# A change to a kernel

A Trainium2 kernel in Tile for eight cores. Each change is traced through the code before it is run; then its result is given, and at the end why.

## The inputs

From the reference program:

~~~python
kernel_name = 'mk_adj_resnorm_d1_adj_r2_2c1de7'
_drawn_inputs = setup_float32
def setup_float32(seed: int=0):
    np.random.seed(seed)
    _w = jnp.asarray
    def _rec_inputs():
        import jax
        import jax.numpy as jnp
        _gk = jax.random.key(0)
        x = -0.000929 + 1 * jax.random.normal(jax.random.fold_in(_gk, 1), (8192, 128), jnp.float32)
        _a = jax.random.bernoulli(jax.random.fold_in(_gk, 2), 0.000244141, (8192, 8192))
        _a = jnp.logical_or(_a, jnp.eye(8192, dtype=bool))
        _af = _a.astype(jnp.float32)
        _af = _af * jax.random.uniform(jax.random.fold_in(_gk, 3), (8192, 8192), jnp.float32, 0.05, 1)
        adj = _af
        return (x, adj)
    x, adj = _rec_inputs()
    def _L0_gnn_setup():
        import jax, jax.numpy as jnp
        import numpy as np
        N = 4096
        F_IN = 128
        F_OUT = 128
        key = jax.random.key(0)
        k1, k2, k3, k4 = jax.random.split(key, 4)
        x = jax.random.normal(k1, (N, F_IN), dtype=jnp.float32)
        adjacency = jax.random.uniform(k2, (N, N), dtype=jnp.float32)
        W = jax.random.normal(k3, (F_OUT, F_IN), dtype=jnp.float32) * (1.0 / np.sqrt(F_IN))
        b = jax.random.normal(k4, (F_OUT,), dtype=jnp.float32) * 0.01
        return {'x': x, 'adjacency': adjacency, 'W': W, 'b': b}
    _L0_gnn_all = _L0_gnn_setup()
    _L0_gnn_in = {k: v for k, v in _L0_gnn_all.items() if k in ('W', 'b')}
    del _L0_gnn_all
    return {'x': x, 'adj': adj, 'L0_gnn_W': _L0_gnn_in['W'], 'L0_gnn_b': _L0_gnn_in['b']}
def setup_float32(seed=0):
    import zlib
    import numpy as np
    out = dict(_drawn_inputs(seed))
    spreads = {}
    factors = {'L0_gnn_b': 6.437}
    for name, (base, spread) in spreads.items():
        noise = np.random.default_rng([zlib.crc32(name.encode()), seed]).standard_normal(out[name].shape)
        drawn = base * np.exp(spread * noise) if base else spread * noise
        out[name] = jnp.asarray(drawn.astype(out[name].dtype))
    for name, factor in factors.items():
        out[name] = (out[name] * factor).astype(out[name].dtype)
    return out
def setup_inputs():
    return {k: jnp.asarray(v).astype(jnp.bfloat16) for k, v in setup_float32(0).items()}
~~~

## The kernel

This version passes the check below.

~~~python
import concourse.bass as bass
from concourse import mybir
from concourse.masks import make_identity
F32 = mybir.dt.float32
BF = mybir.dt.bfloat16
ALU = mybir.AluOpType
ACTF = mybir.ActivationFunctionType
ET = mybir.EngineType
AX = mybir.AxisListType.X
def input_shard_spec():
    return {"adj": (("core_a", "core_b", "hbm"), None)}
def kernel(tc, ins, outs):
    nc = tc.nc
    adj, x, w, b = ins["adj"], ins["x"], ins["L0_gnn_W"], ins["L0_gnn_b"]
    out = outs[0]
    GROUPS = [list(range(8))]
    NT = 8
    with tc.sbuf_pool(name="const", bufs=1) as const, tc.sbuf_pool(
        name="big", bufs=1
    ) as big, tc.tile_pool(name="ps", bufs=1, space=bass.MemoryType.PSUM) as ps, tc.manual_schedule(
        engines={ET.PE, ET.DVE, ET.Activation, ET.Pool}
    ):
        xn = big.tile([128, 32, 2, 128], BF, name="xn", tag="at7")
        wn = const.tile([128, 128], BF, name="wn")
        nc.scalar.dma_start(out=wn[:], in_=w[:, :])
        bt = const.tile([128, 128], BF, name="bt")
        nc.scalar.dma_start(out=bt[:], in_=b[None, :].to_broadcast([128, 128]))
        pid = nc.scalar.partition_id()
        xo = const.tile([128, 8, 128], BF, name="xo")
        nc.scalar.dma_start(
            out=xo[:].rearrange("p (u b) f -> p u b f", u=4),
            in_=x[bass.ds(pid * 1024, 1024), :].rearrange("(u p b) f -> p u b f", u=4, b=2),
        )
        av = adj[:, :].rearrange("(u h i r b) (p g c) -> u b h g p r i c", u=4, h=2, i=2, b=2, g=4, p=2)
        xv = x[:, :].rearrange("(p g v k c b) f -> v p g c k (b f)", p=2, g=4, v=2, k=8, b=2)
        nat = {}
        def load_x(v):
            for p in range(2):
                for g in range(4):
                    nc.sync.dma_start(
                        out=xn[g * 32 : (g + 1) * 32, p * 16 + v * 8 : p * 16 + v * 8 + 8].rearrange(
                            "c k b f -> c k (b f)"
                        ),
                        in_=xv[v, p, g],
                    )
        def load_a(t):
            for h in range(2):
                an = big.tile([128, 2, 2048], BF, name=f"an{t}_{h}", tag="nat", bufs=4)
                for g in range(4):
                    for p in range(2):
                        nc.sync.dma_start(
                            out=an[g * 32 : (g + 1) * 32, :, p * 1024 : (p + 1) * 1024],
                            in_=av[t // 2, t % 2, h, g, p],
                        )
                nat[t, h] = an
        load_x(0)
        load_a(0)
        load_a(1)
        load_x(1)
        for t in range(2, NT):
            load_a(t)
        idf = const.tile([128, 128], F32, name="idf")
        make_identity(nc, idf[:])
        idb = const.tile([128, 128], BF, name="idb")
        nc.vector.tensor_copy(idb[:], idf[:])
        sel = const.tile([128, 4, 32], F32, name="sel")
        nc.vector.tensor_copy(sel[:, 0, :], idf[:, 0:32])
        for g in range(1, 4):
            nc.vector.tensor_tensor(
                out=sel[:, 0, :], in0=sel[:, 0, :], in1=idf[:, g * 32 : (g + 1) * 32], op=ALU.add
            )
        for i in range(1, 4):
            nc.vector.tensor_copy(sel[:, i, :], sel[:, 0, :])
        imask = const.tile([128, 4], F32, name="imask")
        nc.vector.tensor_reduce(out=imask[:], in_=idf[:].rearrange("p (i r) -> p i r", r=32), axis=AX, op=ALU.add)
        onec = const.tile([128, 1], BF, name="onec")
        nc.vector.memset(onec[:], 1.0)
        epsc = const.tile([128, 1], F32, name="epsc")
        nc.vector.memset(epsc[:], 1e-5)
        warm = const.tile([128, 1], F32, name="warm")
        nc.scalar.activation(out=warm[:], in_=epsc[:], func=ACTF.Sqrt)
        S = big.tile([128, 32, 2, 128], BF, name="S")
        Sv = S[:].rearrange("p k b f -> p (k b) f")
        xnv = xn[:].rearrange("p k b f -> p (k b) f")
        So = const.tile([128, 8, 128], F32, name="So")
        AT = [big.tile([128, 32, 128], F32, name=f"at{t}", tag=f"at{t}") for t in range(NT)]
        atb = [a[:].bitcast(BF).rearrange("p k (i b) -> p k i b", b=2) for a in AT]
        recv = [const.tile([4, 8, 32], F32, name=f"recv{t}") for t in range(NT)]
        sq = [const.tile([4, 32], F32, name=f"sq{t}") for t in range(NT)]
        dT = [const.tile([128, 8], F32, name=f"dT{t}") for t in range(NT)]
        part = [const.tile([128, 4], F32, name=f"part{t}") for t in range(NT)]
        degc = const.tile([128, 8], F32, name="degc")
        dinvc = const.tile([128, 8], F32, name="dinvc")
        junkA = const.tile([128, 2048], BF, name="junkA")
        junkD = const.tile([128, 1024], BF, name="junkD")
        Y = {}
        def y_bank(h):
            Y[h] = ps.tile([128, 2, 128], F32, name=f"Yt{h}", tag=f"Y{h}", padded_shape=[128, 4, 128])
        wT = const.tile([128, 128], BF, name="wT")
        tp_n = [0]
        def s_stage(blocks):
            tps = {}
            def head(n):
                tp = ps.tile([128, 8, 128], BF, name="tp", tag=f"Y{2 + tp_n[0] % 2}")
                tp_n[0] += 1
                for q in range(8):
                    nc.tensor.transpose(tp[:, q, :], blocks[n][0][:, q, :], idb[:])
                tps[n] = tp
            head(0)
            for n, (_, dst) in enumerate(blocks):
                if n + 1 < len(blocks):
                    head(n + 1)
                xt = const.tile([128, 8, 128], BF, name="xt", bufs=2)
                nc.scalar.copy(
                    xt[:].rearrange("p a f -> p (a f)").bitcast(F32),
                    tps[n][:].rearrange("p a f -> p (a f)").bitcast(F32),
                )
                for h in range(2):
                    sp = ps.tile([128, 4, 128], F32, name="sp", tag="st", bufs=2)
                    for q in range(4):
                        nc.tensor.matmul(
                            sp[:, q, :], lhsT=xt[:, h * 4 + q, :], rhs=wT[:],
                            start=q == 0, stop=q == 3, skip_group_check=True,
                        )
                    nc.vector.tensor_tensor(
                        out=dst[:, h * 4 : h * 4 + 4], in0=sp[:],
                        in1=bt[:].unsqueeze(1).to_broadcast([128, 4, 128]), op=ALU.add,
                    )
        first = [True] * 4
        def main(t, s, last=False):
            u, bb = s // 2, s % 2
            for n in range(8):
                par, i = n // 4, n % 4
                kblk = par * 16 + u * 4 + i
                nc.tensor.matmul(
                    Y[t // 2][:, t % 2, :], lhsT=atb[t][:, kblk, :, bb], rhs=S[:, kblk, bb, :],
                    start=first[t // 2], stop=last and n == 7, skip_group_check=True,
                )
                first[t // 2] = False
        def transposes(t, ii):
            for i in ii:
                src = nat[t, i // 2][:].bitcast(F32)[:, i % 2, :]
                nc.vector.transpose(
                    AT[t][:, :, i * 32 : (i + 1) * 32], src.rearrange("p (k c) -> p k c", c=32)
                )
        def rs_dve(t, i):
            a = nat[t, i // 2]
            nc.vector.scalar_tensor_tensor(
                out=junkD[:], in0=a[:, i % 2, 0:1024], scalar=1.0, in1=a[:, i % 2, 1024:2048],
                op0=ALU.mult, op1=ALU.add, accum_out=part[t][:, i : i + 1],
            )
        def rs_act(t, i):
            nc.scalar.activation(
                out=junkA[:], in_=nat[t, i // 2][:, i % 2, :], func=ACTF.Copy, accum_out=part[t][:, i : i + 1]
            )
        def rs_pe(t):
            rc = ps.tile([128, 1], F32, name="rc", tag="sm", bufs=2)
            for k in range(64):
                nc.tensor.matmul(
                    rc[:], lhsT=atb[t][:, k // 2, :, k % 2], rhs=onec[:], start=k == 0, stop=k == 63
                )
            nc.scalar.copy(degc[:, t : t + 1], rc[:])
            nc.scalar.activation(out=part[t][:], in_=imask[:], func=ACTF.Copy, scale=degc[:, t : t + 1])
        def exchange(t):
            rp = ps.tile([4, 32], F32, name="rp", tag="sm", bufs=2)
            nc.tensor.matmul(rp[:], lhsT=part[t][:], rhs=sel[:, 0, :], start=True, stop=True)
            nc.scalar.activation(out=sq[t][:], in_=rp[:], func=ACTF.Sqrt, bias=1.0)
            cc.remote_dma_broadcast_einops(
                recv[t][:], sq[t][:], remote_sem=cc.sems[t], repeat="R p f -> S p R f"
            )
            cc.wait_inc(cc.sems[t], 16, acquire=[recv[t][:]])
        def own_deg(t):
            cp = ps.tile([128, 4], F32, name="cp", tag="sm", bufs=2)
            nc.tensor.matmul(cp[:], lhsT=sel[:].rearrange("p i r -> p (i r)"), rhs=part[t][:], start=True, stop=True)
            junk4 = const.tile([128, 4], F32, name="junk4", bufs=2)
            nc.vector.scalar_tensor_tensor(
                out=junk4[:], in0=cp[:], scalar=1.0, in1=imask[:], op0=ALU.mult, op1=ALU.mult,
                accum_out=degc[:, t : t + 1],
            )
        def dinv_cols(s):
            dp = ps.tile([128, 8], F32, name="dp", tag="sm", bufs=2)
            for par in range(2):
                src = recv[s][:, par * 4 : par * 4 + 4, :].rearrange("i g r -> i (g r)")
                nc.tensor.transpose(dp[:, par * 4 : par * 4 + 4], src, idf[0:4, 0:4])
            nc.vector.reciprocal(dT[s][:], dp[:])
        def scale(s):
            u, bb = s // 2, s % 2
            for par in range(2):
                k0 = par * 16 + u * 4
                if s < 7:
                    nc.gpsimd.tensor_tensor(
                        out=S[:, k0 : k0 + 4, bb, :], in0=S[:, k0 : k0 + 4, bb, :],
                        in1=dT[s][:, par * 4 : par * 4 + 4].unsqueeze(2).to_broadcast([128, 4, 128]),
                        op=ALU.mult,
                    )
                else:
                    for i in range(4):
                        nc.vector.tensor_scalar(
                            out=S[:, k0 + i, bb, :], in0=S[:, k0 + i, bb, :],
                            scalar1=dT[s][:, par * 4 + i : par * 4 + i + 1], scalar2=None, op0=ALU.mult,
                        )
        def s_block(u):
            r = []
            for par in range(2):
                k = (par * 16 + u * 4) * 2
                r.append((xnv[:, k : k + 8], Sv[:, k : k + 8]))
            return r
        def rowsums(t, h):
            if t == 0:
                return
            if t == 1:
                rs_act(t, 2 * h)
                rs_act(t, 2 * h + 1)
            elif h == 0:
                rs_act(t, 0)
                rs_dve(t, 1)
            elif t == NT - 1:
                rs_act(t, 2)
                rs_dve(t, 3)
            else:
                rs_act(t, 2)
                rs_act(t, 3)
        with tc.collective(replica_groups=GROUPS, shared_outs=[r[:] for r in recv], sems=NT) as cc:
            tp = ps.tile([128, 8, 128], BF, name="tp", tag="st", bufs=2)
            nc.tensor.transpose(tp[:, 0, :], wn[:], idb[:])
            nc.vector.tensor_copy(wT[:], tp[:, 0, :])
            s_stage(s_block(0) + s_block(1))
            transposes(0, (0, 1, 2, 3))
            rs_pe(0)
            for t in range(NT):
                if t < 2:
                    y_bank(t)
                if t == 4:
                    y_bank(2)
                    y_bank(3)
                units = [(i, t - 1) for i in range(t)] + [(t, s) for s in range(t)]
                if t == 0:
                    exchange(0)
                if t < NT - 1:
                    rowsums(t + 1, 0)
                    transposes(t + 1, (0, 1))
                if t == 1:
                    s_stage([(xo[:], So[:])])
                if t in (2, 3):
                    s_stage(s_block(t))
                cut = min(6, len(units))
                for un in units[:cut]:
                    main(*un)
                dinv_cols(t)
                scale(t)
                if t:
                    own_deg(t)
                if t < NT - 1:
                    rowsums(t + 1, 1)
                    transposes(t + 1, (2, 3))
                tail = units[cut:]
                for un in tail[: len(tail) - 1]:
                    main(*un)
                if t < NT - 1:
                    exchange(t + 1)
                for un in tail[len(tail) - 1 :]:
                    main(*un)
            nc.scalar.activation(out=dinvc[:], in_=degc[:], func=ACTF.Sqrt, bias=1.0)
            nc.vector.reciprocal(dinvc[:], dinvc[:])
            dinv2 = const.tile([128, 8], F32, name="dinv2")
            nc.vector.tensor_tensor(out=dinv2[:], in0=dinvc[:], in1=dinvc[:], op=ALU.mult)
            for t in range(NT):
                nc.vector.scalar_tensor_tensor(
                    out=So[:, t, :], in0=So[:, t, :], scalar=dinv2[:, t : t + 1], in1=xo[:, t, :],
                    op0=ALU.mult, op1=ALU.add,
                )
        ga = [big.tile([128, 8, 512], BF, name=f"ga{h}", tag="nat", bufs=4) for h in range(2)]
        ov = out[:, :].rearrange("(R u p b) f -> p R u (b f)", R=8, u=4, b=2)
        sums = const.tile([128, 8], F32, name="sums")
        nmean = const.tile([128, 8], F32, name="nmean")
        ssq = const.tile([128, 8], F32, name="ssq")
        rstd = const.tile([128, 8], F32, name="rstd")
        yo = const.tile([128, 8, 128], BF, name="yo")
        junkE = const.tile([128, 128], F32, name="junkE")
        with tc.collective(replica_groups=GROUPS, shared_outs=[g[:] for g in ga], sems=4) as cc2:
            for u in range(4):
                q = slice(2 * u, 2 * u + 2)
                for t in (2 * u, 2 * u + 1):
                    main(t, NT - 1, last=True)
                    nc.vector.scalar_tensor_tensor(
                        out=So[:, t, :], in0=Y[t // 2][:, t % 2, :], scalar=dinvc[:, t : t + 1], in1=So[:, t, :],
                        op0=ALU.mult, op1=ALU.add, accum_out=sums[:, t : t + 1],
                    )
                nc.vector.tensor_scalar(
                    out=nmean[:, q], in0=sums[:, q], scalar1=-1.0 / 128, scalar2=None, op0=ALU.mult
                )
                for t in (2 * u, 2 * u + 1):
                    nc.scalar.activation(
                        out=junkE[:], in_=So[:, t, :], func=ACTF.Square, bias=nmean[:, t : t + 1],
                        accum_out=ssq[:, t : t + 1],
                    )
                nc.scalar.activation(
                    out=rstd[:, q], in_=ssq[:, q], func=ACTF.Sqrt, scale=1.0 / 128, bias=epsc[:]
                )
                nc.vector.reciprocal(rstd[:, q], rstd[:, q])
                for t in (2 * u, 2 * u + 1):
                    nc.vector.tensor_scalar(
                        out=yo[:, t, :], in0=So[:, t, :], scalar1=nmean[:, t : t + 1], scalar2=rstd[:, t : t + 1],
                        op0=ALU.add, op1=ALU.mult,
                    )
                dst = ga[u // 2][:].rearrange("p R (v q) -> p R v q", v=2)[:, :, u % 2, :]
                cc2.remote_dma_broadcast_einops(
                    dst, yo[:, q, :].rearrange("p t f -> p (t f)"), remote_sem=cc2.sems[u], repeat="R p f -> S p R f"
                )
                cc2.wait_inc(cc2.sems[u], 16, acquire=[dst])
                nc.sync.dma_start(out=ov[:, :, u, :], in_=dst)
~~~

## The check

Each version is built for the chip and then run in the instruction-level simulator with its race detector on. The run must end, and the outputs must be finite and agree with the reference within bounds. A version can fail by a data race, a semaphore race, a deadlock, NaN or inf, wrong values, a read of memory that it has not written, or a refusal by the build. The simulator fills memory that was never written with NaN and refuses most reads of bytes that still belong to an earlier tile. Tile gives a tile its slot at its first write; tiles of one tag take their slots in the order in which the code first writes them, while other ready work may be reordered; a deadlock over slots is found when the kernel is built.

## Change 1, to the kernel above

~~~diff
--- before.py
+++ after.py
@@ -15,6 +15,7 @@
     out = outs[0]
     GROUPS = [list(range(8))]
     NT = 8
+    DVE_ROWS = {1: (1,), 2: (1,), 3: (1, 3), 4: (1,), 5: (1, 3), 6: (1,), 7: (1, 3)}
     with tc.sbuf_pool(name="const", bufs=1) as const, tc.sbuf_pool(
         name="big", bufs=1
     ) as big, tc.tile_pool(name="ps", bufs=1, space=bass.MemoryType.PSUM) as ps, tc.manual_schedule(
@@ -31,34 +32,21 @@
             out=xo[:].rearrange("p (u b) f -> p u b f", u=4),
             in_=x[bass.ds(pid * 1024, 1024), :].rearrange("(u p b) f -> p u b f", u=4, b=2),
         )
-        av = adj[:, :].rearrange("(u h i r b) (p g c) -> u b h g p r i c", u=4, h=2, i=2, b=2, g=4, p=2)
-        xv = x[:, :].rearrange("(p g v k c b) f -> v p g c k (b f)", p=2, g=4, v=2, k=8, b=2)
+        av = adj[:, :].rearrange("(u h i r b) (g c) -> u b h g r i c", u=4, h=2, i=2, b=2, g=4)
+        xv = x[:, :].rearrange("(R v k c b) f -> v R c k (b f)", R=8, v=2, k=16, b=2)
+        for v in range(2):
+            for R in range(8):
+                nc.sync.dma_start(
+                    out=xn[R * 16 : (R + 1) * 16, v * 16 : (v + 1) * 16].rearrange("c k b f -> c k (b f)"),
+                    in_=xv[v, R],
+                )
         nat = {}
-        def load_x(v):
-            for p in range(2):
-                for g in range(4):
-                    nc.sync.dma_start(
-                        out=xn[g * 32 : (g + 1) * 32, p * 16 + v * 8 : p * 16 + v * 8 + 8].rearrange(
-                            "c k b f -> c k (b f)"
-                        ),
-                        in_=xv[v, p, g],
-                    )
-        def load_a(t):
+        for t in range(NT):
             for h in range(2):
                 an = big.tile([128, 2, 2048], BF, name=f"an{t}_{h}", tag="nat", bufs=4)
                 for g in range(4):
-                    for p in range(2):
-                        nc.sync.dma_start(
-                            out=an[g * 32 : (g + 1) * 32, :, p * 1024 : (p + 1) * 1024],
-                            in_=av[t // 2, t % 2, h, g, p],
-                        )
+                    nc.sync.dma_start(out=an[g * 32 : (g + 1) * 32], in_=av[t // 2, t % 2, h, g])
                 nat[t, h] = an
-        load_x(0)
-        load_a(0)
-        load_a(1)
-        load_x(1)
-        for t in range(2, NT):
-            load_a(t)
         idf = const.tile([128, 128], F32, name="idf")
         make_identity(nc, idf[:])
         idb = const.tile([128, 128], BF, name="idb")
@@ -85,88 +73,94 @@
         So = const.tile([128, 8, 128], F32, name="So")
         AT = [big.tile([128, 32, 128], F32, name=f"at{t}", tag=f"at{t}") for t in range(NT)]
         atb = [a[:].bitcast(BF).rearrange("p k (i b) -> p k i b", b=2) for a in AT]
-        recv = [const.tile([4, 8, 32], F32, name=f"recv{t}") for t in range(NT)]
-        sq = [const.tile([4, 32], F32, name=f"sq{t}") for t in range(NT)]
+        recv = [const.tile([128, 8], F32, name=f"recv{t}") for t in range(NT)]
         dT = [const.tile([128, 8], F32, name=f"dT{t}") for t in range(NT)]
+        dinv2 = const.tile([128, 8], F32, name="dinv2")
+        sq = [const.tile([16, 8], F32, name=f"sq{t}") for t in range(NT)]
         part = [const.tile([128, 4], F32, name=f"part{t}") for t in range(NT)]
-        degc = const.tile([128, 8], F32, name="degc")
+        deg1 = const.tile([128, 8], F32, name="deg1")
         dinvc = const.tile([128, 8], F32, name="dinvc")
         junkA = const.tile([128, 2048], BF, name="junkA")
         junkD = const.tile([128, 1024], BF, name="junkD")
+        wT = const.tile([128, 128], BF, name="wT")
         Y = {}
         def y_bank(h):
             Y[h] = ps.tile([128, 2, 128], F32, name=f"Yt{h}", tag=f"Y{h}", padded_shape=[128, 4, 128])
-        wT = const.tile([128, 128], BF, name="wT")
-        tp_n = [0]
         def s_stage(blocks):
             tps = {}
             def head(n):
-                tp = ps.tile([128, 8, 128], BF, name="tp", tag=f"Y{2 + tp_n[0] % 2}")
-                tp_n[0] += 1
+                tps[n] = ps.tile([128, 8, 128], BF, name="tp", tag=f"Y{n % 2}")
                 for q in range(8):
-                    nc.tensor.transpose(tp[:, q, :], blocks[n][0][:, q, :], idb[:])
-                tps[n] = tp
+                    nc.tensor.transpose(tps[n][:, q, :], blocks[n][0][:, q, :], idb[:])
             head(0)
             for n, (_, dst) in enumerate(blocks):
                 if n + 1 < len(blocks):
                     head(n + 1)
                 xt = const.tile([128, 8, 128], BF, name="xt", bufs=2)
-                nc.scalar.copy(
+                nc.vector.tensor_copy(
                     xt[:].rearrange("p a f -> p (a f)").bitcast(F32),
                     tps[n][:].rearrange("p a f -> p (a f)").bitcast(F32),
                 )
                 for h in range(2):
-                    sp = ps.tile([128, 4, 128], F32, name="sp", tag="st", bufs=2)
+                    sp = ps.tile([128, 4, 128], F32, name="sp", tag=f"Y{2 + h}")
                     for q in range(4):
                         nc.tensor.matmul(
                             sp[:, q, :], lhsT=xt[:, h * 4 + q, :], rhs=wT[:],
                             start=q == 0, stop=q == 3, skip_group_check=True,
                         )
-                    nc.vector.tensor_tensor(
-                        out=dst[:, h * 4 : h * 4 + 4], in0=sp[:],
+                    st = const.tile([128, 4, 128], F32, name="st", bufs=2)
+                    nc.scalar.copy(st[:], sp[:])
+                    nc.gpsimd.tensor_tensor(
+                        out=dst[:, h * 4 : h * 4 + 4], in0=st[:],
                         in1=bt[:].unsqueeze(1).to_broadcast([128, 4, 128]), op=ALU.add,
                     )
         first = [True] * 4
         def main(t, s, last=False):
             u, bb = s // 2, s % 2
             for n in range(8):
-                par, i = n // 4, n % 4
-                kblk = par * 16 + u * 4 + i
                 nc.tensor.matmul(
-                    Y[t // 2][:, t % 2, :], lhsT=atb[t][:, kblk, :, bb], rhs=S[:, kblk, bb, :],
+                    Y[t // 2][:, t % 2, :], lhsT=atb[t][:, 8 * u + n, :, bb], rhs=S[:, 8 * u + n, bb, :],
                     start=first[t // 2], stop=last and n == 7, skip_group_check=True,
                 )
                 first[t // 2] = False
-        def transposes(t, ii):
-            for i in ii:
-                src = nat[t, i // 2][:].bitcast(F32)[:, i % 2, :]
+        def transposes(t, h):
+            for i in (2 * h, 2 * h + 1):
+                src = nat[t, h][:].bitcast(F32)[:, i % 2, :]
                 nc.vector.transpose(
-                    AT[t][:, :, i * 32 : (i + 1) * 32], src.rearrange("p (k c) -> p k c", c=32)
-                )
-        def rs_dve(t, i):
-            a = nat[t, i // 2]
-            nc.vector.scalar_tensor_tensor(
-                out=junkD[:], in0=a[:, i % 2, 0:1024], scalar=1.0, in1=a[:, i % 2, 1024:2048],
-                op0=ALU.mult, op1=ALU.add, accum_out=part[t][:, i : i + 1],
-            )
-        def rs_act(t, i):
-            nc.scalar.activation(
-                out=junkA[:], in_=nat[t, i // 2][:, i % 2, :], func=ACTF.Copy, accum_out=part[t][:, i : i + 1]
-            )
+                    AT[t][:, :, i * 32 : (i + 1) * 32].rearrange("p k (a c) -> p k a c", a=2),
+                    src.rearrange("p (a k c) -> p k a c", a=2, c=16),
+                )
+        def rowsums(t, h):
+            if t == 0:
+                return
+            a = nat[t, h]
+            for i in (2 * h, 2 * h + 1):
+                acc = part[t][:, i : i + 1]
+                if i in DVE_ROWS[t]:
+                    nc.vector.scalar_tensor_tensor(
+                        out=junkD[:], in0=a[:, i % 2, 0:1024], scalar=1.0, in1=a[:, i % 2, 1024:2048],
+                        op0=ALU.mult, op1=ALU.add, accum_out=acc,
+                    )
+                else:
+                    nc.scalar.activation(out=junkA[:], in_=a[:, i % 2, :], func=ACTF.Copy, accum_out=acc)
         def rs_pe(t):
             rc = ps.tile([128, 1], F32, name="rc", tag="sm", bufs=2)
             for k in range(64):
                 nc.tensor.matmul(
                     rc[:], lhsT=atb[t][:, k // 2, :, k % 2], rhs=onec[:], start=k == 0, stop=k == 63
                 )
-            nc.scalar.copy(degc[:, t : t + 1], rc[:])
-            nc.scalar.activation(out=part[t][:], in_=imask[:], func=ACTF.Copy, scale=degc[:, t : t + 1])
+            dc = const.tile([128, 1], F32, name="dc")
+            nc.scalar.copy(dc[:], rc[:])
+            nc.scalar.activation(out=part[t][:], in_=imask[:], func=ACTF.Copy, scale=dc[:])
         def exchange(t):
-            rp = ps.tile([4, 32], F32, name="rp", tag="sm", bufs=2)
-            nc.tensor.matmul(rp[:], lhsT=part[t][:], rhs=sel[:, 0, :], start=True, stop=True)
-            nc.scalar.activation(out=sq[t][:], in_=rp[:], func=ACTF.Sqrt, bias=1.0)
+            rp = ps.tile([16, 4, 2], F32, name="rp", tag="sm", bufs=2)
+            for hh in range(2):
+                nc.tensor.matmul(
+                    rp[:, :, hh], lhsT=sel[:, 0, hh * 16 : hh * 16 + 16], rhs=part[t][:], start=True, stop=True
+                )
+            nc.scalar.activation(out=sq[t][:], in_=rp[:].rearrange("p a b -> p (a b)"), func=ACTF.Copy)
             cc.remote_dma_broadcast_einops(
-                recv[t][:], sq[t][:], remote_sem=cc.sems[t], repeat="R p f -> S p R f"
+                recv[t][:], sq[t][:], remote_sem=cc.sems[t], repeat="R p f -> S (R p) f"
             )
             cc.wait_inc(cc.sems[t], 16, acquire=[recv[t][:]])
         def own_deg(t):
@@ -174,101 +168,64 @@
             nc.tensor.matmul(cp[:], lhsT=sel[:].rearrange("p i r -> p (i r)"), rhs=part[t][:], start=True, stop=True)
             junk4 = const.tile([128, 4], F32, name="junk4", bufs=2)
             nc.vector.scalar_tensor_tensor(
-                out=junk4[:], in0=cp[:], scalar=1.0, in1=imask[:], op0=ALU.mult, op1=ALU.mult,
-                accum_out=degc[:, t : t + 1],
-            )
-        def dinv_cols(s):
-            dp = ps.tile([128, 8], F32, name="dp", tag="sm", bufs=2)
-            for par in range(2):
-                src = recv[s][:, par * 4 : par * 4 + 4, :].rearrange("i g r -> i (g r)")
-                nc.tensor.transpose(dp[:, par * 4 : par * 4 + 4], src, idf[0:4, 0:4])
-            nc.vector.reciprocal(dT[s][:], dp[:])
+                out=junk4[:], in0=cp[:], scalar=1.0, in1=imask[:], op0=ALU.add, op1=ALU.mult,
+                accum_out=deg1[:, t : t + 1],
+            )
+        def own_term(t):
+            c = slice(t, t + 1)
+            nc.gpsimd.tensor_scalar(out=dinvc[:, c], in0=deg1[:, c], scalar1=-0.5, scalar2=None, op0=ALU.pow)
+            nc.gpsimd.tensor_tensor(out=dinv2[:, c], in0=dinvc[:, c], in1=dinvc[:, c], op=ALU.mult)
+            nc.gpsimd.scalar_tensor_tensor(
+                out=So[:, t, :], in0=So[:, t, :], scalar=dinv2[:, c], in1=xo[:, t, :], op0=ALU.mult, op1=ALU.add
+            )
         def scale(s):
             u, bb = s // 2, s % 2
-            for par in range(2):
-                k0 = par * 16 + u * 4
-                if s < 7:
+            eng = nc.gpsimd if s < NT - 1 else nc.vector
+            eng.tensor_scalar(
+                out=dT[s][:], in0=recv[s][:], scalar1=1.0, scalar2=-0.5, op0=ALU.add, op1=ALU.pow
+            )
+            if s < NT - 1:
+                for k in (0, 4):
+                    sl = S[:, 8 * u + k : 8 * u + k + 4, bb, :]
                     nc.gpsimd.tensor_tensor(
-                        out=S[:, k0 : k0 + 4, bb, :], in0=S[:, k0 : k0 + 4, bb, :],
-                        in1=dT[s][:, par * 4 : par * 4 + 4].unsqueeze(2).to_broadcast([128, 4, 128]),
+                        out=sl, in0=sl, in1=dT[s][:, k : k + 4].unsqueeze(2).to_broadcast([128, 4, 128]),
                         op=ALU.mult,
                     )
-                else:
-                    for i in range(4):
-                        nc.vector.tensor_scalar(
-                            out=S[:, k0 + i, bb, :], in0=S[:, k0 + i, bb, :],
-                            scalar1=dT[s][:, par * 4 + i : par * 4 + i + 1], scalar2=None, op0=ALU.mult,
-                        )
-        def s_block(u):
-            r = []
-            for par in range(2):
-                k = (par * 16 + u * 4) * 2
-                r.append((xnv[:, k : k + 8], Sv[:, k : k + 8]))
-            return r
-        def rowsums(t, h):
-            if t == 0:
-                return
-            if t == 1:
-                rs_act(t, 2 * h)
-                rs_act(t, 2 * h + 1)
-            elif h == 0:
-                rs_act(t, 0)
-                rs_dve(t, 1)
-            elif t == NT - 1:
-                rs_act(t, 2)
-                rs_dve(t, 3)
             else:
-                rs_act(t, 2)
-                rs_act(t, 3)
+                for k in range(8):
+                    sl = S[:, 8 * u + k, bb, :]
+                    nc.vector.tensor_scalar(
+                        out=sl, in0=sl, scalar1=dT[s][:, k : k + 1], scalar2=None, op0=ALU.mult
+                    )
         with tc.collective(replica_groups=GROUPS, shared_outs=[r[:] for r in recv], sems=NT) as cc:
-            tp = ps.tile([128, 8, 128], BF, name="tp", tag="st", bufs=2)
+            tp = ps.tile([128, 8, 128], BF, name="tp", tag="Y0")
             nc.tensor.transpose(tp[:, 0, :], wn[:], idb[:])
             nc.vector.tensor_copy(wT[:], tp[:, 0, :])
-            s_stage(s_block(0) + s_block(1))
-            transposes(0, (0, 1, 2, 3))
+            blocks = [(xnv[:, n * 8 : n * 8 + 8], Sv[:, n * 8 : n * 8 + 8]) for n in range(8)]
+            s_stage(blocks + [(xo[:], So[:])])
+            for h in range(4):
+                y_bank(h)
+            transposes(0, 0)
+            transposes(0, 1)
             rs_pe(0)
+            exchange(0)
             for t in range(NT):
-                if t < 2:
-                    y_bank(t)
-                if t == 4:
-                    y_bank(2)
-                    y_bank(3)
                 units = [(i, t - 1) for i in range(t)] + [(t, s) for s in range(t)]
-                if t == 0:
-                    exchange(0)
+                scale(t)
                 if t < NT - 1:
                     rowsums(t + 1, 0)
-                    transposes(t + 1, (0, 1))
-                if t == 1:
-                    s_stage([(xo[:], So[:])])
-                if t in (2, 3):
-                    s_stage(s_block(t))
-                cut = min(6, len(units))
-                for un in units[:cut]:
-                    main(*un)
-                dinv_cols(t)
-                scale(t)
-                if t:
-                    own_deg(t)
+                    transposes(t + 1, 0)
+                own_deg(t)
+                own_term(t)
                 if t < NT - 1:
                     rowsums(t + 1, 1)
-                    transposes(t + 1, (2, 3))
-                tail = units[cut:]
-                for un in tail[: len(tail) - 1]:
+                    transposes(t + 1, 1)
+                for un in units[:-1]:
                     main(*un)
                 if t < NT - 1:
                     exchange(t + 1)
-                for un in tail[len(tail) - 1 :]:
+                for un in units[-1:]:
                     main(*un)
-            nc.scalar.activation(out=dinvc[:], in_=degc[:], func=ACTF.Sqrt, bias=1.0)
-            nc.vector.reciprocal(dinvc[:], dinvc[:])
-            dinv2 = const.tile([128, 8], F32, name="dinv2")
-            nc.vector.tensor_tensor(out=dinv2[:], in0=dinvc[:], in1=dinvc[:], op=ALU.mult)
-            for t in range(NT):
-                nc.vector.scalar_tensor_tensor(
-                    out=So[:, t, :], in0=So[:, t, :], scalar=dinv2[:, t : t + 1], in1=xo[:, t, :],
-                    op0=ALU.mult, op1=ALU.add,
-                )
         ga = [big.tile([128, 8, 512], BF, name=f"ga{h}", tag="nat", bufs=4) for h in range(2)]
         ov = out[:, :].rearrange("(R u p b) f -> p R u (b f)", R=8, u=4, b=2)
         sums = const.tile([128, 8], F32, name="sums")
@@ -282,8 +239,9 @@
                 q = slice(2 * u, 2 * u + 2)
                 for t in (2 * u, 2 * u + 1):
                     main(t, NT - 1, last=True)
+                for t in (2 * u, 2 * u + 1):
                     nc.vector.scalar_tensor_tensor(
-                        out=So[:, t, :], in0=Y[t // 2][:, t % 2, :], scalar=dinvc[:, t : t + 1], in1=So[:, t, :],
+                        out=So[:, t, :], in0=Y[u][:, t % 2, :], scalar=dinvc[:, t : t + 1], in1=So[:, t, :],
                         op0=ALU.mult, op1=ALU.add, accum_out=sums[:, t : t + 1],
                     )
                 nc.vector.tensor_scalar(
~~~

### Trace

1. Hunks in order.
 - `DVE_ROWS` is added.
 - `av` and `xv` are regrouped. x arrives in 16 DMAs ahead of adj, and each `an` takes 4 DMAs.
 - `recv` becomes [128, 8], `sq` [16, 8]. `dinv2` moves up and `degc` becomes `deg1`.
 - `s_stage` uses PSUM tags Y0 to Y3, copies by DVE and ACT, and adds on Pool through a new `st` tile.
 - `main` indexes `8 * u + n`.
 - `transposes` gets a 4-D view.
 - `rowsums` is table-driven.
 - `rs_pe` writes `dc`.
 - `exchange` makes two matmuls into `rp` [16, 4, 2] and uses a new repeat pattern.
 - `own_deg` adds 1. `own_term` is new, on Pool. `dinv_cols` goes, and `scale` computes the power.
 - The loop is reordered, with one `s_stage` over nine blocks. The closing dinv code goes, and the epilogue's mains are grouped.

2. Does the x layout hold together? `"(R v k c b) f"` with R=8, v=2, k=16, b=2 leaves c=16. Row = R·1024 + v·512 + k·32 + 2c + b. It lands at partition R·16+c, block K = v·16+k, so S[R·16+c, K, b] holds node R·1024 + 32K + 2c + b. Each DMA is [16, 16, 256] on both sides; the 16 cover 128 partitions and 32 blocks. Every byte of `xn` is written.

3. Does AT use the same node order? `an[g*32+r, i, c]` holds column g·2048+c. As F32 there are 1024 pairs per row, and `"p (a k c) -> p k a c"` with a=2, c=16 gives k=32 and pair j = a·512 + k·16 + c. Each 32-element block is (a, c). After the 32×32 transpose, partition g·32+a·16+c, block k, column i·32+r holds columns g·2048 + a·1024 + 32k + 2c + b. With R = 2g+a that is partition R·16+c and node R·1024+32k+2c+b, as in step 2. First block: g=0, a=0, k=0. Last: g=3, a=1, k=31, c=15 gives 7168+992+30+b = 8190+b. The pairing is right.

4. Is the 4-D operand legal? The source has free steps 16, 512, 1 with counts 32, 2, 16: three free dims beside the partition. The Trainium skill's SBUF page gives an operand a 4-D element pattern and takes partitions from dim 0, which is a plain row step here. The destination view splits contiguous columns. The Trainium skill does not give a special pattern rule for the block transpose, so a little doubt stays on it.

5. Does the exchanged degree reach the right S block? `sel[:, 0, hh*16:...]` has ones where p%32 = hh·16+c. So `rp[c, i, hh]` is the degree of row u·256 + 64i + 2(hh·16+c) + b, and flat column 2i+hh. That node's K is 8u + 2i + hh. `(R p)` puts sender R at partitions R·16 to R·16+15, matching S[R·16+c, 8u+k]. Shape [16, 8] eight times fills [128, 8]. Columns 0 and 7 are K=8u and 8u+7.

6. Does the second `start=True` in `rp` destroy the first column? The PSUM page says it clears bits over the bank, not data. Neither matmul accumulates, and both end before the ACT read of `rp`. Both columns survive.

7. Do the semaphore counts still agree? One broadcast per `cc.sems[t]`, and `wait_inc(..., 16, ...)` as before. The passing code used 16 for a 4-partition send and, in `cc2`, for a 128-partition send, so the count does not follow partitions. Sixteen rows leave it at 16. `scale` reads `recv[s]` after that acquire. How the builder forms the rank-dependent partition offset is not printed.

8. Can the PSUM tags block? Tags Y0 to Y3 take one bank each and `sm` two: six of eight. The wT tile uses Y0 and is read into `wT` before head(0) needs Y0. head(1) takes Y1. At n=1, head(2) takes Y0 after the n=0 copy; at n=7, head(8) takes Y0 after block 6's copy. `sp` alternates Y2 and Y3, each freed by `nc.scalar.copy(st[:], sp[:])`. `y_bank` tiles get first writes only in `main`, after all of these. No request precedes the reads that free its slot. For `sm`: rc, rp(0), cp(0), rp(1), cp(1), each with a reader already earlier in program order.

9. Is Pool kept out of PSUM? `st`, `bt`, `S`, `So`, `recv`, `dT`, `deg1`, `xo` are all SBUF. Pool `tensor_scalar` with `ALU.pow` and Pool `scalar_tensor_tensor` are new forms; the Trainium skill does not list a ban on either. The DVE form of `scale` at s=7 also uses pow. Bases are degree plus 1, above 1, so no NaN arises from the power.

10. Is the own term right? `own_deg` accumulates (cp+1)·imask; one imask entry per partition is 1, giving deg+1. For t=0, `part[0]` is imask times `dc`, whose selection sum gives deg again. `own_term` makes dinvc = (deg+1)^-0.5, squares it, and applies dinv2·So + xo. It runs for t=0..7, covering every column the epilogue reads. `So` comes from block 8 of `s_stage` before the loop.

11. Are all units covered with ready data? t=0: none, and `units[:-1]`, `units[-1:]` are empty. t=1: (0,0), (1,0). t=4: (0..3, 3) and (4, 0..3). t=7: (0..6, 6) and (7, 0..6). Together all s≤6 pairs occur once; s=7 is in the epilogue. scale(t-1) precedes unit s=t-1, and AT[t] is transposed in iteration t-1. The first start in each Y bank hits its even t, whose clear lets the odd half overwrite on first use.

12. Are `part` columns complete? t=1 to 7 have table keys, t=0 returns first. For t=3: i=0, 2 on ACT, 1, 3 on DVE. Both halves precede `exchange(t + 1)`. The four `nat` slots are freed by transposes and rowsums in load order. `xn` shares at7 with AT[7], first written in iteration 6, long after all xn reads.

13. Can cores wait on each other for ever? exchange(0) precedes scale(0), and exchange(t+1) precedes scale(t+1). Work before exchange(t+1) needs only recv up to t. The wait graph steps forward in t.

14. Does space grow? `st` adds 4 KiB, while the eight `recv` tiles drop from 1 KiB to 32 B each. It shrinks. The DVE fp32-view copy of `tp` replaces an ACT one on a same-width view; PSUM reads and SBUF writes are legal there.

15. Weighing: no index, slot or count fault was found. The riskiest new access is the broadcast into `recv` by `"R p f -> S (R p) f"`, read in `scale`; it is closed by `cc.wait_inc(cc.sems[t], 16, acquire=[recv[t][:]])`. Remaining doubt is a build refusal of a Pool power form, the 4-D transpose or the partition-offset broadcast. The forecast is a pass.

Verdict before the run: it passes the check (chance of passing: 77 in 100).

### Result

The version was refused by the build.

~~~text
AssertionError: tensor_scalar on nc.gpsimd: op0=add and op1=pow must each be one of bypass, add, subtract, mult, max, min, is_equal, is_gt, is_ge, is_le, is_lt, the Pool engine's TENSOR_SCALAR op set (neuron-cc: NCC_IXCG966 "Instruction engine check failed (Pool)"; a bit-vector op pair is a Vector-engine-only form there, NCC_IBIR766). not_equal and the bit-vector ops run on nc.vector.tensor_scalar; divide, pow, mod and abs_max on neither engine's tensor_scalar
~~~

## Trying a fix

The message refuses `tensor_scalar` on `nc.gpsimd` with op0=add and op1=pow: the form of `scale(s)` for s < 7, first reached at `scale(0)`. The change brought it in with `eng.tensor_scalar(... op1=ALU.pow)`. The message adds that pow runs on neither engine's `tensor_scalar`, so the `nc.vector` arm at s = 7 and the pow in `own_term` carry the same slip. A repair has to supply (degree+1)^-0.5 without pow in `tensor_scalar`. A Sqrt with bias 1.0 fits in `exchange`, where ACT already copies `rp`; `recv` then holds the root, and a Vector reciprocal gives `dT`. In `own_term`, `deg1` already holds degree+1, so a plain Sqrt and a reciprocal give `dinvc`. The Pool `scalar_tensor_tensor` there was not yet reached; it goes to the Vector engine, where the passing kernel ran that form.

~~~diff
--- before.py
+++ after.py
@@ -159,5 +159,7 @@
                     rp[:, :, hh], lhsT=sel[:, 0, hh * 16 : hh * 16 + 16], rhs=part[t][:], start=True, stop=True
                 )
-            nc.scalar.activation(out=sq[t][:], in_=rp[:].rearrange("p a b -> p (a b)"), func=ACTF.Copy)
+            nc.scalar.activation(
+                out=sq[t][:], in_=rp[:].rearrange("p a b -> p (a b)"), func=ACTF.Sqrt, bias=1.0
+            )
             cc.remote_dma_broadcast_einops(
                 recv[t][:], sq[t][:], remote_sem=cc.sems[t], repeat="R p f -> S (R p) f"
@@ -174,15 +176,13 @@
         def own_term(t):
             c = slice(t, t + 1)
-            nc.gpsimd.tensor_scalar(out=dinvc[:, c], in0=deg1[:, c], scalar1=-0.5, scalar2=None, op0=ALU.pow)
+            nc.scalar.activation(out=dinvc[:, c], in_=deg1[:, c], func=ACTF.Sqrt)
+            nc.vector.reciprocal(dinvc[:, c], dinvc[:, c])
             nc.gpsimd.tensor_tensor(out=dinv2[:, c], in0=dinvc[:, c], in1=dinvc[:, c], op=ALU.mult)
-            nc.gpsimd.scalar_tensor_tensor(
+            nc.vector.scalar_tensor_tensor(
                 out=So[:, t, :], in0=So[:, t, :], scalar=dinv2[:, c], in1=xo[:, t, :], op0=ALU.mult, op1=ALU.add
             )
         def scale(s):
             u, bb = s // 2, s % 2
-            eng = nc.gpsimd if s < NT - 1 else nc.vector
-            eng.tensor_scalar(
-                out=dT[s][:], in0=recv[s][:], scalar1=1.0, scalar2=-0.5, op0=ALU.add, op1=ALU.pow
-            )
+            nc.vector.reciprocal(dT[s][:], recv[s][:])
             if s < NT - 1:
                 for k in (0, 4):
~~~

No pow is left, and Sqrt, reciprocal and the Vector `scalar_tensor_tensor` all ran in the passing kernel. No tile, slot or semaphore count changes. DVE now waits for `recv[t]` before the transposes of t+1, but `exchange(t)` stands earlier on every core, so the wait graph still steps forward. The remaining risk is a form after the first refusal or a wrong broadcast layout: `"R p f -> S (R p) f"` at a rank's partition offset was already accepted once by `exchange(0)`. Chance of passing: 80 in 100.

The patched version passed the check.

The run confirms that no `ALU.pow` is left to refuse and that the values agree; nothing was run on a chip. The patch cures the fault. It gives up the Pool power and the Pool `scalar_tensor_tensor` of the own term, whose `dinv2` product stays on Pool, and in program order DVE now waits for `recv[t]` before the transposes of t+1. No run tested alone whether Pool's `scalar_tensor_tensor` had to move, so that hunk is not proven necessary.

## Why change 1 failed

The deciding rule is the build's own: an instruction on an engine takes a fixed op set, and pow lies outside that of `tensor_scalar` on both Pool and Vector. The rule comes from the message. Before the change, a `Sqrt` activation and `nc.vector.reciprocal` formed the inverse root, and no `tensor_scalar` call asked for more than mult and add.

On a chip. The build refuses this version, so no program exists and nothing reaches a chip.

The trace in hindsight. Step 9 went wrong. It called the Pool `tensor_scalar` with `ALU.pow` a new form, then let it stand because it had found no ban, which settles legality by the absence of a rule. That amounts to assuming that an op which `ALU` names is accepted by every instruction and engine. It noted that DVE also uses pow at s=7 and left that unexamined as well.

The printed code gave a warning. No line of the earlier kernel used pow in any instruction; it reached the same value by two other operations. That is a reason for suspicion; the op list itself is the checker's rule.

Step 15 did name a Pool power form as remaining doubt, yet ranked the broadcast as riskier. The other two doubts it named, the 4-D transpose and the partition-offset broadcast, stand in the patched version, which passed. The layout, slot and unit counts recount correctly.

To carry over. When a change replaces a square root and reciprocal by `ALU.pow`, check that op against the op set of the very instruction and engine: an op that `ALU` names need not be one that `tensor_scalar` takes, on Pool or on Vector.
